# A change to a kernel

A Trainium2 kernel in raw Bass. Each change is traced through the code before it is run; then its result is given, and at the end why.

## The inputs

From the reference program:

~~~python
kernel_name = 'mk_lm_tower_d2_tok_ids512_r4_d45d56'
~~~

The reference program's inputs, by name, type and shape:

~~~text
x: int32 [16, 128]
L0_tok_E: float32 [30522, 128]
L0_tok_Wq: float32 [128, 16]
L0_tok_bq: float32 [16]
L0_tok_Wk: float32 [128, 16]
L0_tok_bk: float32 [16]
L0_tok_Wv: float32 [128, 16]
L0_tok_bv: float32 [16]
L0_tok_Wo: float32 [128, 128]
L0_tok_bo: float32 [128]
L0_tok_ln_g: float32 [128]
L0_tok_ln_b: float32 [128]
L0_tok_W1: float32 [128, 512]
L0_tok_b1: float32 [512]
L0_tok_W2: float32 [512, 128]
L0_tok_b2: float32 [128]
L0_attn_ip_w: float32 [128, 128]
L0_attn_ip_b: float32 [128]
L0_attn_fw_ln_g: float32 [2, 128]
L0_attn_fw_ln_b: float32 [2, 128]
L0_attn_fw_slow_w: float32 [2, 1544, 128]
L0_attn_fw_out_w: float32 [2, 128, 512]
L0_attn_ff_ln_g: float32 [128]
L0_attn_ff_ln_b: float32 [128]
L0_attn_ff_w1: float32 [512, 128]
L0_attn_ff_b1: float32 [512]
L0_attn_ff_w2: float32 [128, 512]
L0_attn_ff_b2: float32 [128]
L0_ffn_ln_in_g: float32 [128]
L0_ffn_ln_in_b: float32 [128]
L0_ffn_router_w: float32 [128, 16]
L0_ffn_router_b: float32 [16]
L0_ffn_ew1: float32 [16, 128, 512]
L0_ffn_eb1: float32 [16, 512]
L0_ffn_ew2: float32 [16, 512, 128]
L0_ffn_eb2: float32 [16, 128]
L0_ffn_sw1: float32 [128, 256]
L0_ffn_sb1: float32 [256]
L0_ffn_sw2: float32 [256, 128]
L0_ffn_sb2: float32 [128]
L0_ffn_ff_ln_g: float32 [128]
L0_ffn_ff_ln_b: float32 [128]
L0_ffn_ff_w1: float32 [128, 512]
L0_ffn_ff_b1: float32 [512]
L0_ffn_ff_w2: float32 [512, 128]
L0_ffn_ff_b2: float32 [128]
L1_attn_in_proj_w: float32 [3, 512, 128]
L1_attn_conv_w: float32 [3, 256, 4]
L1_attn_conv_b: float32 [3, 256]
L1_attn_x_proj_w: float32 [3, 64, 256]
L1_attn_dt_proj_w: float32 [3, 256, 32]
L1_attn_dt_proj_b: float32 [3, 256]
L1_attn_A_log: float32 [3, 256, 16]
L1_attn_D_param: float32 [3, 256]
L1_attn_out_proj_w: float32 [3, 128, 256]
L1_attn_ln_g: float32 [3, 128]
L1_attn_ln_b: float32 [3, 128]
L1_attn_lstm_w_ih: float32 [2, 256, 128]
L1_attn_lstm_w_hh: float32 [2, 256, 64]
L1_attn_lstm_b_ih: float32 [2, 256]
L1_attn_lstm_b_hh: float32 [2, 256]
L1_attn_fusion_w: float32 [128, 256]
L1_attn_fusion_b: float32 [128]
L1_ffn_gate_w: float32 [64, 128]
L1_ffn_w1: float32 [64, 128, 64]
L1_ffn_w3: float32 [64, 128, 64]
L1_ffn_w2: float32 [64, 64, 128]
L1_ffn_sw1: float32 [128, 128]
L1_ffn_sw3: float32 [128, 128]
L1_ffn_sw2: float32 [128, 128]
~~~

## The kernel

This version passes the check below. Parts that the changes do not touch are left out, as marked.

~~~python
import numpy as np
from contextlib import ExitStack
import concourse.bass as bass
from concourse import mybir
from concourse.bass import ds
FP32 = mybir.dt.float32
BF16 = mybir.dt.bfloat16
U32 = mybir.dt.uint32
ALU = mybir.AluOpType
ACT = mybir.ActivationFunctionType
AX = mybir.AxisListType
P = 128
# ... lines 13 to 30 left out
        last = nc.vector.bn_stats(stats[:, j, :], psum[:, j, :])
# ... lines 32 to 35 left out
        last = nc.vector.bn_aggr(moments[:, j, :], stats[:, j, :])
# ... lines 37 to 65 left out
def norm_scale(nc, act, dst, src, gain_bias, s, k):
    for g in range(GROUPS):
        act.wait_ge(s["xT_mm"], GROUPS * k + g + 1)
        if gain_bias is None:
            last = nc.scalar.activation(dst(g), src(g), ACT.Copy)
# ... lines 71 to 73 left out
def token_stage(nc, io, m, weights):
    LAYERS, DH, HEADS = 4, 16, 8
# ... lines 76 to 83 left out
    with ExitStack() as mem:
# ... lines 85 to 106 left out
        A = [m.bank[2 * g] for g in range(GROUPS)]
# ... lines 108 to 118 left out
        with nc.Block() as block:
# ... lines 120 to 343 left out
            def _(pe):
# ... lines 345 to 375 left out
                def attended(it):
# ... lines 377 to 380 left out
                    nc.tensor.matmul(B[g], centre[:, :], hT[:, g, :], start=True, stop=False, skip_group_check=True)
                    pe.wait_ge(s["vn_done"], n)
                    for j in range(GS):
                        last = nc.tensor.matmul(B4[g][:, j, :], v[:, g, j, :], es[:, g, j, :], start=False, stop=(j == GS - 1), skip_group_check=True)
# ... lines 385 to 459 left out
def combine_ffn_stage(nc, io, m, x):
# ... lines 461 to 463 left out
    with ExitStack() as mem:
# ... lines 465 to 479 left out
        def seqs(g):
            return slice(GS * g, GS * (g + 1))
        with nc.Block() as block:
# ... lines 483 to 533 left out
                normed(GROUPS - 1)
                finish(GROUPS - 2)
                finish(GROUPS - 1)
                dve.wait_ge(s["down_done"], GROUPS)
            @block.tensor
            def _(pe):
                pe.wait_ge(s["w_in"], 96)
                for g in range(GROUPS):
                    pe.wait_ge(s["xh_done"], g + 1)
                    if g >= 2:
                        pe.wait_ge(s["xT_done"], g - 1)
                    for j in range(GS):
                        last = nc.tensor.transpose(turn_ps[g % 2][:, j, :], n["xh"][:, g, j, :], m.ident)
                    last.then_inc(s["xT_mm"], 1)
                    pe.wait_ge(s["xT_done"], g + 1)
                    for c in range(FC):
                        if g > 0:
                            pe.wait_ge(s["up_done"], FC * (g - 1) + c + 1)
                        nc.tensor.matmul(up_ps[c], w1[:, c * P:(c + 1) * P], xT[:, g, :], start=True, stop=True).then_inc(s["up_mm"], 1)
                    if g >= 2:
                        pe.wait_ge(s["down_done"], g - 1)
                    for c in range(FC):
                        pe.wait_ge(s["up_done"], FC * g + c + 1)
                        for j in range(GS):
                            if c == 0:
                                nc.tensor.matmul(down_ps[g % 2][:, j, :], m.ones_row[0:1, 0:P], b2[:, :], start=(j == 0), stop=False, skip_group_check=True)
                            last = nc.tensor.matmul(down_ps[g % 2][:, j, :], up[:, g % 2, c, j * P:(j + 1) * P], w2[:, c, :], start=False,
                                                    stop=(c == FC - 1), skip_group_check=True)
                    last.then_inc(s["down_mm"], 1)
    close_semaphores(nc, s)
def delta_rule_stage(nc, io, m, w):
    H, DH = 8, 64
    HH = H // 2
    BLK, NB = 32, 4
    LAG = 11
    SLOTS = 4
    LAYERS = 2
    ITEMS = LAYERS * BATCH
    FC = 4
    GROUP = P // (NB * H)
    s = open_semaphores(nc, "zeroed stats_done mom_done ln_done rstd_done pair_stats pair_mom pair_ln pair_rstd xh_done xT_mm hT_done qk_mm vb_mm mx_done sub_done "
                            "eb_done ebp_done beta_done exp_done sum_done rz_done norm_done turn_mm turned a_mm a_done pt_mm pt_done v_done "
                            "blocks_out blocks_in multiplied subtracted selected inv_done inv_out xt_in0 xt_in1 xt_in2 xt_in3 "
                            "bt_mm bt_done r_mm u_done u_mm o_mm o_done out_mm out_done "
                            "xf_done tf_mm tf_done up_mm up_done down_mm ffn_done")
    xt_in = [s["xt_in%d" % k] for k in range(SLOTS)]
    with ExitStack() as mem:
        def sb(name, shape, dt=FP32):
            return mem.enter_context(nc.sbuf_tensor("fw_" + name, shape, dt))
        causal = w["causal"]
        eps = sb("eps", [P, 1])
        stats, mom = sb("stats", [P, BATCH, 6]), sb("mom", [P, BATCH, 2])
        logv, rstd = sb("logv", [P, BATCH]), sb("rstd", [P, BATCH])
        pair_stats, pair_mom = sb("pair_stats", [P, 2, 6]), sb("pair_mom", [P, ITEMS, 2, 2])
        pair_log, pair_rstd = sb("pair_log", [P, 2]), sb("pair_rstd", [P, ITEMS, 2])
        xf, xfT, up = sb("xf", [P, D]), sb("xfT", [P, P]), sb("up", [P, FC, P])
        xh, hT = sb("xh", [P, D]), sb("hT", [P, P])
        mx, zs, rz = (sb(x, [P, 2, 2 * H]) for x in ("mx", "zs", "rz"))
        eb, beta = sb("eb", [P, H]), sb("beta", [P, 2, H])
        qk = sb("qk", [P, 2, 2 * H, DH])
        qkT = sb("qkT", [P, 2, HH, P])
        A = sb("A", [P, LAG, H, P])
        PT = sb("PT", [P, LAG, H, P])
        vb = sb("vb", [P, LAG, H, DH])
        XT = sb("XT", [P, SLOTS, H, P])
        nBT = sb("nBT", [P, H, (NB - 1) * BLK])
        U = sb("U", [P, H, DH])
        OT = sb("OT", [P, HH, P])
        Z = m.zeros[:, :].rearrange("p (k t c) -> p k t c", k=2, t=BLK)
        Y = sb("Y", [P, BLK, BLK])
        tmp = sb("tmp", [P, 256])
        misc, bv, RU, BT = m.bank[0], m.bank[3], m.bank[7], m.bank[6]
        xT_ps, beta_ps, out_ps = misc[:, 0:P], misc[:, P:P + H], misc[:, 2 * P:3 * P]
        qk_ps = m.psum[:, 1:3, :].rearrange("p n (h e) -> p (n h) e", h=H)
        S = [m.bank[4 + par][:, :].rearrange("p (j c) -> p j c", j=HH) for par in range(2)]
        bv8 = bv[:, :].rearrange("p (h e) -> p h e", h=H)
        RU8 = RU[:, :].rearrange("p (h e) -> p h e", h=H)
        BT4 = BT[:, :].rearrange("p (j c) -> p j c", j=HH)
        O4 = RU[:, :].rearrange("p (j c) -> p j c", j=HH)
        tf_ps, down_ps = m.bank[2][:, 0:P], m.bank[2][:, P:2 * P]
# ... lines 614 to 619 stand in the diff
            return 0 <= e < BATCH
        def again(j):
            return BATCH <= j < ITEMS
        def pairs_until(t):
            return t - LAG if t >= LAG + 1 else 0
        with nc.Block() as block:
            @block.sync
            def _(sp):
                sp.wait_ge(m.slots_zeroed, m.slots_zeroed_count)
                sp.wait_ge(s["zeroed"], 2)
                def extract(j):
                    sp.wait_ge(s["a_done"], j + 1)
                    for i in range(NB):
                        sp.dma_start(blocks[j, i].rearrange("h a b -> a h b"),
                                     A[BLK * i:BLK * (i + 1), j % LAG, :, BLK * i:BLK * (i + 1)]).then_inc(s["blocks_out"], 16)
                def load_problems(g):
                    sp.wait_ge(s["blocks_out"], 16 * NB * GROUP * (g + 1))
                    if g >= 2:
                        sp.wait_ge(s["inv_done"], g - 1)
                    sp.dma_start(Z[:, g % 2].rearrange("p t c -> p (t c)"),
                                 blocks[GROUP * g:GROUP * (g + 1)].rearrange("j i h a b -> (j i h) (a b)")).then_inc(s["blocks_in"], 16)
                def store_inverses(g):
                    sp.wait_ge(s["inv_done"], g + 1)
                    sp.dma_start(inverses[GROUP * g:GROUP * (g + 1)].rearrange("j i h b a -> (j i h) (b a)"),
                                 Y[:, :, :].rearrange("p b a -> p (b a)")).then_inc(s["inv_out"], 16)
                    sp.wait_ge(s["inv_out"], 16 * (g + 1))
                    for j in range(GROUP * g, GROUP * (g + 1)):
                        if j >= SLOTS:
                            sp.wait_ge(s["r_mm"], j - SLOTS + 1)
                            sp.wait_ge(s["bt_mm"], 2 * (j - SLOTS) + 2)
                        for i in range(NB):
                            sp.dma_start(XT[BLK * i:BLK * (i + 1), j % SLOTS, :, BLK * i:BLK * (i + 1)],
                                         inverses[j, i].rearrange("h b a -> b h a")).then_inc(xt_in[j % SLOTS], 16)
                stores_after = {7: 0}
                stores_after.update({GROUP * g + 6: g for g in range(1, ITEMS // GROUP - 1)})
                for j in range(ITEMS):
                    extract(j)
                    if j % GROUP == GROUP - 1:
                        load_problems(j // GROUP)
                    if j in stores_after:
                        store_inverses(stores_after[j])
                store_inverses(ITEMS // GROUP - 1)
            @block.gpsimd
            def _(pool):
                nc.gpsimd.memset(eps[:, :], EPS).then_inc(s["zeroed"], 1)
                nc.gpsimd.memset(XT[:, :, :, :], 0.0).then_inc(s["zeroed"], 1)
                steps = 0
                for g in range(ITEMS // GROUP):
                    pool.wait_ge(s["blocks_in"], 16 * (g + 1))
                    z = Z[:, g % 2]
                    for u in range(1, BLK - 1):
                        rows = BLK - 1 - u
                        part = tmp[:, 0:rows * u].rearrange("p (t c) -> p t c", t=rows)
                        if steps > 0:
                            pool.wait_ge(s["subtracted"], steps)
                        nc.gpsimd.tensor_tensor(part, z[:, u + 1:BLK, u:u + 1].to_broadcast([P, rows, u]),
                                                z[:, u:u + 1, 0:u].to_broadcast([P, rows, u]), ALU.mult).then_inc(s["multiplied"], 1)
                        steps += 1
                        pool.wait_ge(s["multiplied"], steps)
                        nc.gpsimd.tensor_tensor(z[:, u + 1:BLK, 0:u], z[:, u + 1:BLK, 0:u], part, ALU.subtract).then_inc(s["subtracted"], 1)
                    pool.wait_ge(s["subtracted"], steps)
                    if g > 0:
                        pool.wait_ge(s["inv_out"], 16 * g)
                    nc.gpsimd.affine_select(out=Y[:, :, :], in_=z.rearrange("p t c -> p c t"), compare_op=ALU.is_gt, fill=0.0, base=0,
                                            pattern=[[-1, BLK], [1, BLK]], channel_multiplier=0).then_inc(s["selected"], 1)
                    pool.wait_ge(s["selected"], g + 1)
                    nc.gpsimd.memset(Y[:, :, :].rearrange("p b a -> p (b a)")[:, 0:BLK * BLK:BLK + 1], -1.0).then_inc(s["inv_done"], 1)
            @block.scalar
            def _(act):
                nc.scalar.preload_act_table_set("natural_log_exp_and_others")
                act.wait_ge(w["loaded"], w["loads"])
                act.wait_ge(s["zeroed"], 1)
                def roots(k, seqs):
                    act.wait_ge(s["mom_done"], k + 1)
                    nc.scalar.activation(logv[:, seqs], mom[:, seqs, 1], ACT.Ln, bias=eps[:, 0:1]).then_inc(s["ln_done"], 1)
                    act.wait_ge(s["ln_done"], k + 1)
                    nc.scalar.activation(rstd[:, seqs], logv[:, seqs], ACT.Exp, scale=-0.5).then_inc(s["rstd_done"], 1)
                def pair_roots(t, count):
                    act.wait_ge(s["pair_mom"], count)
                    nc.scalar.activation(pair_log[:, :], pair_mom[:, t % ITEMS, :, 1], ACT.Ln, bias=eps[:, 0:1]).then_inc(s["pair_ln"], 1)
                    act.wait_ge(s["pair_ln"], count)
                    nc.scalar.activation(pair_rstd[:, t % ITEMS, :], pair_log[:, :], ACT.Exp, scale=-0.5).then_inc(s["pair_rstd"], 1)
                def hidden(j):
                    act.wait_ge(s["xT_mm"], j + 1)
# ... lines 704 to 710 stand in the diff
                        act.wait_ge(s["u_mm"], 3 * j)
                    for i in range(1, NB):
                        last = nc.scalar.activation(nBT[0:BLK * i, HH * half:HH * (half + 1), BLK * (i - 1):BLK * i],
                                                    BT4[0:BLK * i, :, BLK * i:BLK * (i + 1)], ACT.Copy)
                    last.then_inc(s["bt_done"], 1)
                roots(0, slice(0, GROUP))
                hidden(0)
                roots(1, slice(GROUP, BATCH))
                for t in TURNS:
                    f, b, n, e = t, t - LAG, t - LAG + 1, t - LAG - 1
                    if feeds(e) or again(f + 2):
                        pair_roots(t, pairs_until(t))
                    if front(b):
                        for i in (1, 2):
                            act.wait_ge(s["u_mm"], 3 * b + i)
                            rows_of_u(i)
                    if front(f - 1):
                        act.wait_ge(s["turn_mm"], f)
                        if f > 1:
                            act.wait_ge(s["pt_mm"], f - 1)
                        for k in range(2):
                            last = nc.scalar.activation(qkT[:, k], S[k], ACT.Copy)
                        last.then_inc(s["turned"], 1)
                    if front(b):
                        act.wait_ge(s["u_mm"], 3 * b + 3)
                        rows_of_u(3)
                    if front(f):
                        act.wait_ge(s["vb_mm"], f + 1)
                        if f > 0:
                            act.wait_ge(s["ebp_done"], f)
                        nc.scalar.activation(eb[:, :], beta_ps, ACT.Exp, scale=-1.0).then_inc(s["eb_done"], 1)
                        act.wait_ge(s["sub_done"], f + 1)
                        nc.scalar.activation(qk[:, f % 2], qk[:, f % 2], ACT.Exp).then_inc(s["exp_done"], 1)
                    if feeds(e):
                        act.wait_ge(s["tf_mm"], e + 1)
                        nc.scalar.activation(xfT[:, :], tf_ps, ACT.Identity, bias=w["ffn_gb"][:, 1:2],
                                             scale=w["ffn_gb"][:, 0:1]).then_inc(s["tf_done"], 1)
                    if front(n):
                        links(0, n)
                    if front(b):
                        act.wait_ge(s["o_mm"], b + 1)
                        if b > 0:
                            act.wait_ge(s["out_mm"], b)
                        nc.scalar.activation(OT[:, :, :], O4, ACT.Copy).then_inc(s["o_done"], 1)
                    if front(f + 1):
                        hidden(f + 1)
                    if feeds(e):
                        act.wait_ge(s["up_mm"], e + 1)
                        for c in range(FC):
                            last = nc.scalar.activation(up[:, c, :], up_ps[:, c, :], ACT.Relu, bias=w["b1"][:, c:c + 1])
                        last.then_inc(s["up_done"], 1)
                    if front(n):
                        links(1, n)
                        act.wait_ge(s["r_mm"], n + 1)
                        if n > 0:
                            act.wait_ge(s["o_mm"], n)
                        rows_of_u(0)
            @block.vector
            def _(dve):
                dve.wait_ge(w["loaded"], w["loads"])
                def statistics(k, seqs):
                    for j in seqs:
                        last = nc.vector.bn_stats(stats[:, j, :], m.res[:, j, :])
                    last.then_inc(s["stats_done"], 1)
                    dve.wait_ge(s["stats_done"], k + 1)
                    for j in seqs:
                        last = nc.vector.bn_aggr(mom[:, j, :], stats[:, j, :])
                    last.then_inc(s["mom_done"], 1)
                def pair_statistics(t, count):
                    for k, j in enumerate((t - LAG - 1, t + 2 - BATCH)):
                        if 0 <= j < BATCH:
                            dve.wait_ge((s["out_done"], s["ffn_done"])[k], j + 1)
                            last = nc.vector.bn_stats(pair_stats[:, k, :], m.res[:, j, :])
                    last.then_inc(s["pair_stats"], 1)
                    dve.wait_ge(s["pair_stats"], count)
                    if count >= 3:
                        dve.wait_ge(s["pair_ln"], count - 1)
                    for k, j in enumerate((t - LAG - 1, t + 2 - BATCH)):
                        if 0 <= j < BATCH:
                            last = nc.vector.bn_aggr(pair_mom[:, t % ITEMS, k, :], pair_stats[:, k, :])
# ... lines 791 to 803 left out
                def value(j):
                    dve.wait_ge(s["vb_mm"], j + 1)
                    dve.wait_ge(s["beta_done"], j + 1)
                    if j >= LAG:
                        dve.wait_ge(s["r_mm"], j - LAG + 1)
                    nc.vector.scalar_tensor_tensor(out=vb[:, j % LAG], in0=bv8, scalar=-1.0, in1=beta[:, j % 2, :].unsqueeze(2).to_broadcast([P, H, DH]),
# ... lines 810 to 813 left out
                for t in TURNS:
                    f, b, e = t, t - LAG, t - LAG - 1
# ... lines 816 to 821 left out
                    if front(f):
# ... lines 823 to 828 left out
                        nc.vector.tensor_tensor(qk[:, x], qk_ps, mx[:, x, :].unsqueeze(2).to_broadcast([P, 2 * H, DH]),
# ... lines 830 to 843 left out
                    if front(f - 1):
                        j = f - 1
                        dve.wait_ge(s["a_mm"], j + 1)
                        if j >= LAG:
                            dve.wait_ge(s["bt_mm"], 2 * (j - LAG) + 2)
                            dve.wait_ge(s["blocks_out"], 16 * NB * GROUP * ((j - LAG) // GROUP + 1))
                        dve.wait_ge(s["beta_done"], j + 1)
                        for par in range(2):
                            last = nc.vector.tensor_tensor(A[:, j % LAG, par:H:2, :], S[par],
                                                           beta[:, j % 2, par:H:2].unsqueeze(2).to_broadcast([P, HH, P]), ALU.mult)
                        last.then_inc(s["a_done"], 1)
                    if front(f):
                        dve.wait_ge(s["sum_done"], f + 1)
                        nc.vector.reciprocal(rz[:, x, :], zs[:, x, :]).then_inc(s["rz_done"], 1)
                        dve.wait_ge(s["rz_done"], f + 1)
                        nc.vector.tensor_tensor(qk[:, x], qk[:, x], rz[:, x, :].unsqueeze(2).to_broadcast([P, 2 * H, DH]),
                                                ALU.mult).then_inc(s["norm_done"], 1)
                    if front(f - 1):
                        j = f - 1
                        dve.wait_ge(s["pt_mm"], j + 1)
                        if j >= LAG:
                            dve.wait_ge(s["o_mm"], j - LAG + 1)
                        for par in range(2):
                            last = nc.vector.tensor_tensor(PT[:, j % LAG, par:H:2, :], S[par],
                                                           causal[:, :].unsqueeze(1).to_broadcast([P, HH, P]), ALU.mult)
                        last.then_inc(s["pt_done"], 1)
                    if front(b):
                        dve.wait_ge(s["out_mm"], b + 1)
                        to = m.res if b < BATCH else m.h
                        nc.vector.tensor_tensor(to[:, b % BATCH, :], out_ps, to[:, b % BATCH, :], ALU.add).then_inc(s["out_done"], 1)
                    if feeds(e):
                        dve.wait_ge(s["down_mm"], e + 1)
                        nc.vector.tensor_tensor(m.res[:, e, :], down_ps, m.res[:, e, :], ALU.add).then_inc(s["ffn_done"], 1)
                dve.wait_ge(s["out_done"], ITEMS)
            @block.tensor
            def _(pe):
                pe.wait_ge(w["loaded"], w["loads"])
                def turn_hidden(j):
                    pe.wait_ge(s["xh_done"], j + 1)
                    if j > 0:
                        pe.wait_ge(s["eb_done"], j)
                    nc.tensor.transpose(xT_ps, xh[:, :], m.ident).then_inc(s["xT_mm"], 1)
                def queries_keys(j):
                    pe.wait_ge(s["hT_done"], j + 1)
                    if j > 0:
                        pe.wait_ge(s["sub_done"], j)
                    if feeds(j - LAG - 2):
                        pe.wait_ge(s["ffn_done"], j - LAG - 1)
                    wqkv = w["qkv"][j // BATCH]
                    for k in range(2):
                        last = nc.tensor.matmul(m.bank[1 + k][:, :], hT[:, :], wqkv[:, k, :], start=True, stop=True)
                    last.then_inc(s["qk_mm"], 1)
                def values_beta(j):
                    if j > 0:
                        pe.wait_ge(s["v_done"], j)
                    nc.tensor.matmul(beta_ps, hT[:, :], w["beta"][j // BATCH][:, :], start=True, stop=True)
                    nc.tensor.matmul(bv[:, :], hT[:, :], w["qkv"][j // BATCH][:, 2, :], start=True, stop=True).then_inc(s["vb_mm"], 1)
                def turn_queries_keys(j):
                    pe.wait_ge(s["norm_done"], j + 1)
                    if j > 0:
                        pe.wait_ge(s["pt_done"], j)
                    for k in range(2):
                        for h in range(HH):
                            last = nc.tensor.transpose(S[k][:, h, :], qk[:, j % 2, H * k + 2 * h:H * k + 2 * h + 2, :].rearrange("p h e -> p (h e)"), m.ident)
                    last.then_inc(s["turn_mm"], 1)
                def scores(k, sem):
                    for h in range(H):
                        lo = DH * (h % 2)
                        last = nc.tensor.matmul(S[h % 2][:, h // 2, :], qkT[lo:lo + DH, 1, h // 2, :], qkT[lo:lo + DH, k, h // 2, :], start=True, stop=True)
                    last.then_inc(sem, 1)
                def links(half, j):
                    if 2 * j + half > 0:
                        pe.wait_ge(s["bt_done"], 2 * j + half)
                    if half == 0:
                        pe.wait_ge(xt_in[j % SLOTS], 16 * NB * (j // SLOTS + 1))
                    for h in range(HH * half, HH * (half + 1)):
                        last = nc.tensor.matmul(BT4[:, h % HH, :], A[:, j % LAG, h, :], XT[:, j % SLOTS, h, :], start=True, stop=True)
                    last.then_inc(s["bt_mm"], 1)
                def right_side(j):
                    if j > 0:
                        pe.wait_ge(s["o_done"], j)
# ... lines 925 to 940 stand in the diff
                    for h in range(H):
                        lo = DH * (h % 2)
                        last = nc.tensor.matmul(O4[lo:lo + DH, h // 2, :], U[:, h, :], PT[:, j % LAG, h, :], start=True, stop=True)
                    last.then_inc(s["o_mm"], 1)
                def output(j):
                    pe.wait_ge(s["o_done"], j + 1)
                    if j > 0:
                        pe.wait_ge(s["out_done"], j)
                    if j >= BATCH:
                        nc.tensor.matmul(out_ps, m.ident, m.res[:, j - BATCH, :], start=True, stop=False)
                    for h in range(HH):
                        last = nc.tensor.matmul(out_ps, OT[:, h, :], w["out"][j // BATCH][:, h, :], start=(h == 0 and j < BATCH), stop=(h == HH - 1))
                    last.then_inc(s["out_mm"], 1)
                def feed_turn(j):
                    pe.wait_ge(s["xf_done"], j + 1)
                    pe.wait_ge(s["sub_done"], j + LAG + 2)
                    nc.tensor.transpose(tf_ps, xf[:, :], m.ident).then_inc(s["tf_mm"], 1)
                def feed_up(j):
                    pe.wait_ge(s["tf_done"], j + 1)
                    for c in range(FC):
                        last = nc.tensor.matmul(up_ps[:, c, :], w["w1"][:, c * P:(c + 1) * P], xfT[:, :], start=True, stop=True)
                    last.then_inc(s["up_mm"], 1)
                def feed_down(j):
                    pe.wait_ge(s["up_done"], j + 1)
                    nc.tensor.matmul(down_ps, m.ones_row[0:1, 0:P], w["b2"][:, :], start=True, stop=False)
                    for c in range(FC):
                        last = nc.tensor.matmul(down_ps, up[:, c, :], w["w2"][:, c, :], start=False, stop=(c == FC - 1))
                    last.then_inc(s["down_mm"], 1)
                turn_hidden(0)
                for t in TURNS:
                    f, b, n, e = t, t - LAG, t - LAG + 1, t - LAG - 1
                    if front(b):
                        block_row(1, b)
                    if front(f):
                        queries_keys(f)
                    if front(b):
                        block_row(2, b)
                    if front(f - 1):
                        turn_queries_keys(f - 1)
                    if front(b):
                        block_row(3, b)
                    if front(f):
                        if b > 0:
                            pe.wait_ge(s["out_done"], b)
                        values_beta(f)
                    if feeds(e):
                        feed_turn(e)
                    if front(n):
                        links(0, n)
                    if front(f - 1):
                        pe.wait_ge(s["turned"], f)
                        scores(1, s["a_mm"])
                    if feeds(e):
                        feed_up(e)
                    if front(b):
                        read_out(b)
                    if front(f + 1):
                        turn_hidden(f + 1)
                    if front(n):
                        links(1, n)
                    if front(f - 1):
                        pe.wait_ge(s["a_done"], f)
                        scores(0, s["pt_mm"])
                    if feeds(e):
                        feed_down(e)
                    if front(n):
                        right_side(n)
                    if front(b):
                        if front(f + 1):
                            pe.wait_ge(s["hT_done"], f + 2)
                        output(b)
    close_semaphores(nc, s)
def token_attention_stage(nc, io, m):
    with ExitStack() as mem:
        def sb(name, shape, dt=FP32):
            return mem.enter_context(nc.sbuf_tensor("aw_" + name, shape, dt))
        m.res = sb("res", [P, BATCH, D])
        w = dict(gb=[sb("gb%d" % k, [P, 2]) for k in range(2)], qkv=[sb("qkv%d" % k, [P, 3, 512]) for k in range(2)],
                 beta=[sb("beta%d" % k, [P, 8]) for k in range(2)], out=[sb("out%d" % k, [P, 4, D]) for k in range(2)],
                 causal=sb("causal", [P, P]), ffn_gb=sb("ffn_gb", [P, 2]), w1=sb("w1", [P, 512]), b1=sb("b1", [P, 4]),
# ... lines 1021 to 1035 left out
DIN, NSTATE, NTAPS, DTR = 256, 16, 4, 32
HALVES = DIN // P
GATES, HD = 4, 64
# ... lines 1039 to 1051 left out
def mamba_front_stage(nc, io, m, z, r, layer):
    first = layer == 0
    s = open_semaphores(nc, "which_in w_in made scaled bias_done cleared out_mm stats_done mom_done var_done root_done shift_done xh_done xT_mm xT_done "
                            "in_mm gate_done taps conv_done u_done dbl_mm rows_done hi_done rest_done mid_done split_done rows_out dt_mm x_done abs_done "
                            "e_done w_done ln_done a_exp a_done diff_done masked_done t_done dt_done dtu_done")
    with ExitStack() as mem:
# ... lines 1058 to 1065 left out
        rows = m.zeros[0:2 * DTR, :].rearrange("p (g t) -> p g t", g=GROUPS)
# ... lines 1067 to 1070 left out
        def cols(g):
            return slice(g * GT, (g + 1) * GT)
        def source(g):
            return m.h[:, GS * g:GS * (g + 1), :] if first else rows_ps[g % 2]
        with nc.Block() as block:
            @block.sync
            def _(sp):
# ... lines 1078 to 1082 left out
                for g in range(GROUPS):
                    sp.wait_ge(s["rows_done"], g + 1)
                    sp.dma_start(io["c_rows"][layer][:, cols(g)], rows[DTR + NSTATE:2 * DTR, g, :]).then_inc(s["rows_out"], 16)
# ... lines 1086 to 1104 left out
            def _(act):
# ... lines 1106 to 1113 left out
                def turned(g):
                    act.wait_ge(s["xT_mm"], g + 1)
                    if first:
                        nc.scalar.activation(m.xT[:, g, :], m.bank[g % 2], ACT.Copy).then_inc(s["xT_done"], 1)
# ... lines 1118 to 1123 left out
                def channels(g):
                    act.wait_ge(s["conv_done"], g + 1)
                    nc.scalar.activation(z["u"][:, :, cols(g)], conv[:, g % 2].rearrange("p f j c -> p f (j c)"), ACT.Silu).then_inc(s["u_done"], 1)
                def projected(g):
                    act.wait_ge(s["dbl_mm"], g + 1)
                    nc.scalar.activation(rows[:, g, :], dbl_ps[0:2 * DTR, :], ACT.Copy).then_inc(s["rows_done"], 1)
                    nc.scalar.activation(z["bc"][32:64, g, :], dbl_ps[32:64, :], ACT.Copy).then_inc(s["hi_done"], 1)
# ... lines 1131 to 1181 left out
            def _(dve):
# ... lines 1183 to 1198 left out
                def convolve(g):
                    dve.wait_ge(s["in_mm"], 4 * g + HALVES)
                    if g >= 2:
                        dve.wait_ge(s["u_done"], g - 1)
# ... lines 1203 to 1278 left out
            def _(pe):
                def output(g):
# ... lines 1281 to 1284 left out
                    for j in range(GS):
                        at = slice(g * GT + j * P, g * GT + (j + 1) * P)
# ... lines 1287 to 1309 left out
                def project(g):
                    pe.wait_ge(s["u_done"], g + 1)
# ... lines 1312 to 1316 left out
                def step_in(g, f):
# ... lines 1318 to 1320 left out
                    nc.tensor.matmul(dt_ps, z["dw"][:, f * P:(f + 1) * P], rows[0:DTR, g, :], start=True, stop=True).then_inc(s["dt_mm"], 1)
# ... lines 1322 to 1353 left out
def mamba_scan_stage(nc, io, m, z, r, layer):
# ... lines 1355 to 1363 left out
    with ExitStack() as mem:
# ... lines 1365 to 1386 left out
        def turn(k):
            c = k // NSTATE
            return c, slice(c * GT, (c + 1) * GT), k % NSTATE
        with nc.Block() as block:
# ... lines 1391 to 1421 left out
            def _(act):
# ... lines 1423 to 1428 left out
                def copy_b(k):
# ... lines 1430 to 1432 left out
                    nc.scalar.activation(b_sb[:, k % 2, :], rest_ps, ACT.Copy).then_inc(s["b_copied"], 1)
                def gate_input(i):
# ... lines 1435 to 1437 left out
                    for d in range(2):
                        half = slice(HD * d, HD * (d + 1))
# ... lines 1440 to 1444 left out
                nc.scalar.activation(decay4[:, :, :, 0:1].rearrange("p f b o -> p (f b) o"),
                                     z["dt"][:, 0, 0:HALVES * GS].unsqueeze(2), ACT.Copy, scale=0.0)
                if lstm:
                    nc.scalar.activation(cell_ps, r["cell"][:, :], ACT.Copy).then_inc(s["cell_set"], 1)
# ... lines 1449 to 1466 left out
                if lstm:
                    act.wait_ge(s["hidden_done"], TURNS)
                    nc.scalar.activation(r["cell"][:, :], cell_ps, ACT.Copy).then_inc(s["cell_kept"], 1)
                    act.wait_ge(s["cell_kept"], 1)
            @block.vector
            def _(dve):
# ... lines 1473 to 1476 left out
                def finish(c):
                    dve.wait_ge(s["y_mm"], NSTATE * (c + 1))
                    cols = slice(c * GT, (c + 1) * GT)
# ... lines 1480 to 1506 left out
            def _(pe):
# ... lines 1508 to 1517 left out
                def skip_path(c):
# ... lines 1519 to 1522 left out
                    for f in range(HALVES):
                        last = nc.tensor.matmul(y_ps[:, f, :], diag[:, f, :], z["u"][:, f, c * GT:(c + 1) * GT], start=True, stop=False, skip_group_check=True)
                    last.then_inc(s["du_mm"], 1)
                def accumulate(k, f):
# ... lines 1527 to 1531 left out
                    last = nc.tensor.matmul(y_ps[:, f, :], m.ident, hc[:, k % 2, f, :], start=False, stop=(n == NSTATE - 1), skip_group_check=True)
                    if f == HALVES - 1:
                        last.then_inc(s["y_mm"], 1)
                def lstm_step(k):
# ... lines 1536 to 1539 left out
                    nc.tensor.matmul(step_ps, m.ident, r["pre"][:, first_step + k, :, :].rearrange("p q b -> p (q b)"),
                                     start=True, stop=False, skip_group_check=True)
                    for q in range(GATES):
                        for d in range(2):
                            rows = slice(HD * d, HD * (d + 1))
                            last = nc.tensor.matmul(step_ps[rows, q * BATCH:(q + 1) * BATCH], r["whh"][rows, q, rows], hs[rows, first_step + k, :],
                                                    start=False, stop=(q == GATES - 1), skip_group_check=True)
# ... lines 1547 to 1554 left out
                def lstm_cell(k):
                    pe.wait_ge(s["parts_done"], k + 1)
                    nc.tensor.matmul(cell_ps, half_ident[:, :], parts[:, BATCH:2 * BATCH], start=True, stop=False, skip_group_check=True)
                    nc.tensor.matmul(cell_ps, m.ident, parts[:, 0:BATCH], start=False, stop=True, skip_group_check=True).then_inc(s["cell_mm"], 1)
# ... lines 1559 to 1610 left out
def routing_buffers(sb, tag, experts):
    n = BATCH
    return dict(
        E=experts, scores=sb(tag + "_scores", [P, n, experts]), top=sb(tag + "_top", [P, n, 8]),
        index=sb(tag + "_index", [P, n, 8], U32), indexf=sb(tag + "_indexf", [P, 2, n]),
        chosen=[sb(tag + "_chosen%d" % k, [P, n, experts]) for k in range(2)], both=sb(tag + "_both", [P, n, experts]),
        before=sb(tag + "_before", [P, n + 1, experts]), place=sb(tag + "_place", [P, n, experts]),
# ... lines 1618 to 1622 left out
        last = nc.vector.max(out=r["top"][:, b, :], in_=r["scores"][:, b, :])
# ... lines 1624 to 1626 left out
        last = nc.vector.max_index(r["index"][:, b, :], r["top"][:, b, :], r["scores"][:, b, :])
# ... lines 1628 to 1632 left out
        last = nc.vector.tensor_tensor(r["chosen"][k][:, :, :], r["iota"][:, :].unsqueeze(1).to_broadcast([P, n, E]),
                                       r["indexf"][:, k, :].unsqueeze(2).to_broadcast([P, n, E]), ALU.is_equal)
# ... lines 1635 to 1637 left out
    nc.vector.tensor_tensor(r["both"][:, :, :], r["chosen"][0][:, :, :], r["chosen"][1][:, :, :], ALU.add).then_inc(s["both_done"], 1)
# ... lines 1639 to 1641 left out
        nc.vector.tensor_tensor(r["before"][:, b + 1, :], r["before"][:, b, :], r["both"][:, b, :], ALU.add).then_inc(s["before_done"], 1)
def count_earlier(nc, pe, r, dst, s):
    pe.wait_ge(s["before_done"], BATCH + 1)
    for b in range(BATCH):
        nc.tensor.matmul(dst[:, b, :], r["earlier"][:, :], r["both"][:, b, :], start=True, stop=False, skip_group_check=True)
        last = nc.tensor.matmul(dst[:, b, :], r["ones"][:, :], r["before"][:, b, :], start=False, stop=True, skip_group_check=True)
# ... lines 1648 to 1677 left out
def combine_store_stage(nc, io, m, x):
    s = open_semaphores(nc, "first_done second_done stored")
    with ExitStack() as mem:
        ys = mem.enter_context(nc.sbuf_tensor("c2_y", [P, 2, BATCH, D], FP32))
        with nc.Block() as block:
# ... lines 1683 to 1691 left out
            def _(sp):
                for g in range(GROUPS):
                    sp.wait_ge(s["second_done"], g + 1)
                    seqs = slice(GS * g, GS * (g + 1))
# ... lines 1696 to 1742 left out
def mixture1_route_stage(nc, io, m, x):
    s = open_semaphores(nc, ROUTE_SEMS + "w_in logit_mm max_done shift_done exp_done sum_done rz_done gate_done tiles_mm tiles_done ends_done "
                            "base_done place_done slot_done te_done weights_done comb_done combT_mm combT_done bias_mm bias_done up_mm up_done down_mm down_done")
    with ExitStack() as mem:
# ... lines 1747 to 1760 left out
        tiles, ends, base = sb("r1_tiles", [P, E1]), sb("r1_ends", [P, E1]), sb("r1_base", [P, E1])
# ... lines 1762 to 1774 left out
        with nc.Block() as block:
# ... lines 1776 to 1798 left out
            def _(dve):
# ... lines 1800 to 1832 left out
                nc.vector.tensor_tensor(r["place"][:, :, :], small, over_b(base[:, :]), ALU.add).then_inc(s["place_done"], 1)
                dve.wait_ge(s["place_done"], 1)
                pick(nc, dve, r, r["place"][:, :, :], s, 0)
# ... lines 1836 to 1856 left out
            def _(pe):
                pe.wait_ge(s["w_in"], 176)
                for t in range(BATCH):
                    nc.tensor.matmul(small[:, t, :], m.ones_row[0:1, 0:P], b[:, :], start=True, stop=False, skip_group_check=True)
                    last = nc.tensor.matmul(small[:, t, :], x["hT"][:, t // GS, t % GS * P:(t % GS + 1) * P], w[:, :], start=False, stop=True,
                                            skip_group_check=True)
# ... lines 1863 to 2019 left out
def closing_route_stage(nc, io, m, z, r, x):
    E = E2
# ... lines 2022 to 2026 left out
    with ExitStack() as mem:
# ... lines 2028 to 2031 left out
        iota, earlier, ones = sb("iota", [P, E]), sb("earlier", [P, P]), sb("ones", [P, P])
# ... lines 2033 to 2042 left out
        both, before = sb("both", [P, BATCH, E]), sb("before", [P, BATCH + 1, E])
# ... lines 2044 to 2046 left out
        A = [m.bank[2 * g] for g in range(GROUPS)]
# ... lines 2048 to 2051 left out
        place = [k[:, GS * E:2 * GS * E].rearrange("p (j e) -> p j e", j=GS) for k in A]
        bias_ps = B[GROUPS - 1][:, 0:D]
        by_seq = m.lstmT[:, :].rearrange("p (b t) -> p b t", b=BATCH)
        def seqs(g):
            return slice(GS * g, GS * (g + 1))
        def cols(g):
            return slice(GT * g, GT * (g + 1))
        with nc.Block() as block:
# ... lines 2060 to 2084 left out
            def _(act):
                def lstm_rows(g):
                    nc.scalar.activation(by_seq[0:HD, seqs(g), :], r["hs"][0:HD, 1:P + 1, seqs(g)].rearrange("p t b -> p b t"), ACT.Copy, scale=0.5)
                    nc.scalar.activation(by_seq[HD:P, seqs(g), ::-1], r["hs"][HD:P, 1:P + 1, seqs(g)].rearrange("p t b -> p b t"), ACT.Copy,
# ... lines 2089 to 2107 left out
                def turned(g):
                    act.wait_ge(s["xT_mm"], g + 1)
                    nc.scalar.activation(hT[:, g, :], B[g], ACT.Copy).then_inc(s["hT_done"], 1)
# ... lines 2111 to 2149 left out
            def _(dve):
# ... lines 2151 to 2200 left out
                def pick(g):
                    dve.wait_ge(s["count_mm"], g + 1)
                    for k in range(2):
                        if g > 0:
                            dve.wait_ge(s["picked"], 2 * (g - 1) + k + 1)
                        nc.vector.tensor_tensor(product[:, k], chosen[k][:, seqs(g), :], place[g], ALU.mult).then_inc(s["product_done"], 1)
# ... lines 2207 to 2315 left out
            def _(pe):
# ... lines 2317 to 2342 left out
                def count(g):
                    pe.wait_ge(s["both_done"], g + 1)
                    pe.wait_ge(s["before_done"], GS * (g + 1))
                    nc.tensor.matmul(place[g], earlier[:, :], both[:, seqs(g), :], start=True, stop=False)
                    nc.tensor.matmul(place[g], ones[:, :], before[:, seqs(g), :], start=False, stop=True).then_inc(s["count_mm"], 1)
# ... lines 2348 to 2518 left out
def program(nc, io):
    with ExitStack() as mem:
        m = Model()
        m.psum = mem.enter_context(nc.psum_tensor("psum", [P, 8, 512], FP32))
        m.bank = [m.psum[:, i, :] for i in range(8)]
# ... lines 2524 to 2529 left out
        m.zeros = mem.enter_context(nc.sbuf_tensor("zeros", [P, 16 * D], FP32))
# ... lines 2531 to 2541 left out
def rows(a):
    a = np.asarray(a)
    return a.reshape(-1, P, a.shape[-1]).transpose(1, 0, 2)
def layouts(i):
# ... lines 2546 to 2563 left out
    o["L0_tok_W1"] = rows(i["L0_tok_W1"].T)
    o["L0_tok_W2"] = rows(i["L0_tok_W2"])
# ... lines 2566 to 2573 left out
    o["L0_attn_ff_w2"] = rows(i["L0_attn_ff_w2"].T)
# ... lines 2575 to 2598 left out
    o["L1_attn_fusion_w"] = rows(i["L1_attn_fusion_w"].T)
# ... lines 2600 to 2606 left out
    for n in ("sw2", "ff_w2"):
        o["L0_ffn_" + n] = rows(i["L0_ffn_" + n])
# ... lines 2609 to 2638 left out
~~~

## The check

Each version is built for the chip and then run in the instruction-level simulator with its race detector on. The run must end, and the outputs must be finite and agree with the reference within bounds. A version can fail by a data race, a semaphore race, a deadlock, NaN or inf, wrong values, a read of memory that it has not written, or a refusal by the build. The simulator fills memory that was never written with NaN and refuses most reads of bytes that still belong to an earlier tile.

## Change 1, to the kernel above

~~~diff
--- before.py
+++ after.py
@@ -614,6 +614,9 @@
         up_ps = m.bank[1][:, :].rearrange("p (c t) -> p c t", c=FC)
         blocks, inverses = io["fw_blocks"], io["fw_inverses"]
         TURNS = range(ITEMS + LAG)
+        def place(i, r):
+            g = (i + r) % NB
+            return slice(BLK * g, BLK * (g + 1))
         def front(j):
             return 0 <= j < ITEMS
         def feeds(e):
@@ -704,7 +707,9 @@
                     gb = w["gb"][j // BATCH]
                     nc.scalar.activation(hT[:, :], xT_ps, ACT.Identity, bias=gb[:, 1:2], scale=gb[:, 0:1]).then_inc(s["hT_done"], 1)
                 def rows_of_u(i):
-                    nc.scalar.activation(U[BLK * i:BLK * (i + 1), :, :], RU8[BLK * i:BLK * (i + 1)], ACT.Copy).then_inc(s["u_done"], 1)
+                    for r in range(HH):
+                        last = nc.scalar.activation(U[BLK * i:BLK * (i + 1), 2 * r:2 * r + 2, :], RU8[place(i, r), 2 * r:2 * r + 2, :], ACT.Copy)
+                    last.then_inc(s["u_done"], 1)
                 def links(half, j):
                     act.wait_ge(s["bt_mm"], 2 * j + half + 1)
                     if half == 0 and j > 0:
@@ -925,16 +930,18 @@
                     for h in range(H):
                         for i in range(NB):
                             rows = slice(BLK * i, BLK * (i + 1))
-                            last = nc.tensor.matmul(RU8[rows, h, :], XT[rows, j % SLOTS, h, rows], vb[rows, j % LAG, h, :], start=(h == 0),
+                            last = nc.tensor.matmul(RU8[place(i, h // 2), h, :], XT[rows, j % SLOTS, h, rows], vb[rows, j % LAG, h, :], start=(h == 0),
                                                     stop=False, skip_group_check=True)
                     last.then_inc(s["r_mm"], 1)
                 def block_row(i, j):
                     pe.wait_ge(s["u_done"], NB * j + i)
                     if i == 1:
                         pe.wait_ge(s["bt_done"], 2 * j + 2)
-                    for h in range(H):
-                        last = nc.tensor.matmul(RU8[BLK * i:BLK * (i + 1), h, :], nBT[0:BLK * i, h, BLK * (i - 1):BLK * i], U[0:BLK * i, h, :],
-                                                start=False, stop=(i == NB - 1 and h == H - 1), skip_group_check=True)
+                    for q in range(2):
+                        for r in range(HH):
+                            h = 2 * r + q
+                            last = nc.tensor.matmul(RU8[place(i, r), h, :], nBT[0:BLK * i, h, BLK * (i - 1):BLK * i], U[0:BLK * i, h, :],
+                                                    start=False, stop=(i == NB - 1 and h == H - 1), skip_group_check=True)
                     last.then_inc(s["u_mm"], 1)
                 def read_out(j):
                     pe.wait_ge(s["u_done"], NB * j + NB)
~~~

### Trace

**Step 1. The diff, hunk by hunk.**
- Hunk 1 adds `place(i, r)`, the 32-partition slice of quadrant `(i + r) % NB`, with `BLK, NB = 32, 4`. It is defined beside `front` and `feeds`.
- Hunk 2 (scalar) changes `rows_of_u(i)` from one copy of `RU8[BLK * i:...]` into `U[BLK * i:...]` to four copies, r = 0..3. Each takes heads 2r and 2r+1 from `RU8[place(i, r), ...]`. `u_done` is raised once, on the last copy. RU is `m.bank[7]`.
- Hunk 3a (tensor, `right_side`) moves the output of head h, block i from quadrant i to quadrant `(i + h // 2) % 4` of bank 7. Operands and flags stay.
- Hunk 3b (tensor, `block_row`) moves the output to `place(i, r)` and reorders heads as q outer, r inner, h = 2r + q.

**Step 2. Do all writers and readers agree on the new address?**
`right_side` puts (i, h) at `place(i, h // 2)`. `block_row` uses h = 2r + q with q in {0, 1}, so h // 2 = r and the address is `place(i, r)`. `rows_of_u` reads heads 2r and 2r+1 at `place(i, r)`. For i = 3, h = 5, r = 2, the quadrant is (3+2) % 4 = 1 in all three. For fixed h the map i → (i + r) % 4 is a bijection, so no two blocks share a cell. `place` is a closure in the enclosing function, defined before the engine blocks. The values land consistently, and U keeps its old layout for `read_out`.

**Step 3. Do the `start` flags still clear the right bits?**
The loop is h outer, i inner, with `start=(h == 0)`. At h = 0, r = 0, so i = 0, 1, 2, 3 start quadrants 0, 1, 2, 3, and every quadrant of bank 7 is cleared once. h = 1 writes columns 64..127 of quadrants 0..3 without start. h = 2 (r = 1) writes columns 128..191 of quadrants 1, 2, 3, 0. Each finds its bits clear and overwrites. The PSUM page of the Trainium skill says start clears the bank over the quadrants written, and a later write onto clear bits overwrites. `block_row(i)` then writes `place(i, r)`, where only (i, h) set those columns in that quadrant, so it accumulates on the right partial. `stop` falls on h = 7, which is q = 1, r = 3, the last trip. Accumulation holds as arithmetic.

**Step 4. Is the scalar side ordered and legal?**
For block j, `rows_of_u(0)` follows `act.wait_ge(s["r_mm"], n + 1)`. It reads quadrants 0, 1, 2, 3 for r = 0..3. The tensor engine next touches bank 7 in `block_row(1, j)`, behind `pe.wait_ge(s["u_done"], NB * j + i)`: for j = 0, u_done ≥ 1. The count is unchanged: one increment per call, four per j. `rows_of_u(1)` follows `u_mm >= 3b + 1`, and `block_row(2)` needs u_done ≥ 4j + 2. At j = 5, `block_row(3)` needs 23, reached after `rows_of_u(2)`. `read_out` needs 4j + 4. So tensor writes and scalar reads of bank 7 alternate, even though each now spans all quadrants.
The four copies write disjoint columns of U, and the scalar queue is strict FIFO, so the last copy's increment covers the others. Each copy's input starts at a 32-multiple partition and so does the output, for r = 1..3 at another one; each operand carries its own start address. No illegal operand appears.

**Step 5. Does `block_row` put two row tiles into one quadrant?**
The stationary operand is `nBT[0:BLK * i, ...]` and the moving one `U[0:BLK * i, ...]`; both begin at partition 0 for every h. For i = 1 the row tile starts at 0, and outputs go r = 0..3 to quadrants 1, 2, 3, 0, then again for q = 1. For i = 2, K = 64 from 0; for i = 3, K = 96 from 0. Within one call all matmuls share one row position and differ only by column tile. The PSUM page allows different column tiles in one bank at once. Two calls are separated by u_done, which itself needs the earlier call's u_mm. This hunk closes on the operand slices.

**Step 6. Does `right_side` put two row tiles into one quadrant?**
The operands are `XT[rows, ...]` and `vb[rows, ...]` with `rows = slice(BLK * i, BLK * (i + 1))`: K = 32, row tile 32i. Before the change the output was `RU8[rows, h, :]`, so row tile i always fed quadrant i, and a quadrant of bank 7 had a single row tile as its writer. After the change, in issue order (row tile → quadrant):
- h = 0: 0→0, 1→1, 2→2, 3→3
- h = 1: 0→0, 1→1, 2→2, 3→3
- h = 2: 0→1, 1→2, 2→3, 3→0
- h = 3: 0→1, 1→2, 2→3, 3→0
- h = 4: 0→2, 1→3, 2→0, 3→1
- h = 6: 0→3, 1→0, 2→1, 3→2

At the h = 1 to h = 2 seam, matmul (h=1, i=1) from row tile 1 writes quadrant 1, and three instructions later (h=2, i=0) from row tile 0 writes quadrant 1 of the same bank. Similarly (h=1, i=3) and (h=2, i=2) meet in quadrant 3. The same happens at the seams 3→4 and 5→6.

**Step 7. Does anything order those pairs?**
No wait stands inside the loop; the only increment is `last.then_inc(s["r_mm"], 1)` after all 32. Queue order remains. The TensorE page states that small tiles at different positions run concurrently, with starts about 4 ns apart, while each output streams 64 columns here. Matmuls begin and end in program order, but that does not stop overlap in between. The PSUM page warns that different row tiles may not access the same bank at once, that software must synchronise them, and that two such writes into one bank × quadrant raise a collision at four or more fp32 columns. Here there are 64 columns of fp32. Disjoint columns do not help, as the rule is per bank × quadrant.
The neighbouring code keeps clear of this: `scores` feeds row tiles 0 and 64 into separate banks through `S[h % 2]`, and `lstm_step` pairs row half d with output half d. The changed `right_side` breaks that separation from its first call, `right_side(0)` at t = 10.

**Step 8. Remaining places.**
`read_out` writes `O4[lo:lo + DH, ...]` with K = 128 after u_done ≥ 4j + 4, and `right_side(j)` follows o_done ≥ j; unaffected. No semaphore total changes, so no deadlock is introduced. No new buffer is allocated.

**Step 9. Weighing.**
The layout, flags and cross-engine waits hold together, so wrong values, NaN and a hang look unlikely. The one fault found is in `right_side`: unordered writes from different row tiles into one bank × quadrant, present at every j. The forecast is a PSUM bank conflict reported as a race. The remaining doubt is whether the detector follows two writes on the same tensor queue.

Verdict before the run: it fails with a data race (chance of passing: 30 in 100).

### Result

The version failed with a data race.

~~~text
PsumBankConflict: PSUM bank conflict (core 0): PE WRITE(psum) and the earlier PE WRITE(psum) both use PSUM bank 7, partitions 32-63, and nothing orders them: the earlier instruction is PE instruction #653 and engine PE is only synchronized with PE instructions through #634. PSUM collision: two Tensor Engine matmuls from different row tiles (stationary operands at SBUF partitions 32 and 0, tiling mode 32x32) write the same PSUM bank quadrant (partitions 32-63 and 32-63) without ordering. The PE array runs different row tiles of one tiling mode concurrently; on trn2 this is NRT error 1004 (PSUM_COLLISION) at 4 or more fp32 columns per matmul and silently wrong sums at 1-2 columns.
Prior Instruction I-6184 :  PE Matmult out=[dt.float32@psum_set+134720:[[4096, 32], [1, 64]]] in=[dt.float32@fw_vb_set+180288:[[5632, 32], [1, 64]], dt.float32@fw_XT_set+131232:[[4096, 32], [1, 32]]] start_tensor_calc=False stop_tensor_calc=False tile_size=(32, 32) tile_position=(32, 32) 
Current Instruction I-6187 :  PE Matmult out=[dt.float32@psum_set+134784:[[4096, 32], [1, 64]]] in=[dt.float32@fw_vb_set+128:[[5632, 32], [1, 64]], dt.float32@fw_XT_set+256:[[4096, 32], [1, 32]]] start_tensor_calc=False stop_tensor_calc=False tile_size=(32, 32) tile_position=(0, 32) 
~~~

## Trying a fix

Steps 6 and 7 found it: I-6184, stationary at partition 32, is (h=1, i=1) of `right_side(0)`; I-6187, stationary at 0, is (h=2, i=0). Both write bank 7, partitions 32-63, unordered. The repair must give every writer of a quadrant the same row tile.

~~~diff
--- before.py
+++ after.py
@@ -931,5 +931,5 @@
                         for i in range(NB):
                             rows = slice(BLK * i, BLK * (i + 1))
-                            last = nc.tensor.matmul(RU8[place(i, h // 2), h, :], XT[rows, j % SLOTS, h, rows], vb[rows, j % LAG, h, :], start=(h == 0),
+                            last = nc.tensor.matmul(RU8[place(i, h // 2), h, :], XT[:, j % SLOTS, h, rows], vb[:, j % LAG, h, :], start=(h == 0),
                                                     stop=False, skip_group_check=True)
                     last.then_inc(s["r_mm"], 1)
~~~

All 32 matmuls now start at partition 0 with K = 128, so only column tiles differ. `XT` is zeroed and the loads fill only its diagonal blocks, so the added rows contribute zero while `vb` is finite. `links` already reads these full columns behind the same waits. Rotation, flags and counts stay. The remaining risk is a conflict hidden in the rotated scalar reads, but `u_done`, `u_mm` and `r_mm` alternate the engines there. Chance of passing: 91 in 100.

The patched version passed the check.

The run confirms that the patched version passes the check; it was not run on a chip. The patch cures the fault with no added wait and keeps the whole rotation. It gives up the separate row tiles of `right_side`. "The repair must give every writer of a quadrant the same row tile" is too strong: a semaphore wait between the clashing row tiles would also do. No other printed place needs mending.

## Why change 1 failed

The deciding rule is on the Trainium skill's PSUM page: different row tiles of one tiling mode may not write one bank × quadrant unsynchronised, and queue order is not enough. Before the change, `RU8[rows, h, :]` gave each quadrant a single row tile within `right_side`, which kept these lines safe. A chip would be harmed: the page measures error 1004 at four or more fp32 columns, and each output here has 64.

The trace in hindsight. The forecast was right, and by the real cause. Step 6 decided it: its table of row tile against quadrant named the reported pair. Step 7 added that nothing orders the two. Step 6's "a quadrant of bank 7 had a single row tile as its writer" holds only within `right_side`: `block_row(1, j)` already wrote quadrant 1 from partition 0, but behind the `u_done` wait. Recounted: the first call at t = 10, the count of 23 for `block_row(3)` at j = 5, and the bijection in step 2 all hold. Step 9's doubt, whether the detector follows two writes on one tensor queue, is settled: it does. Step 5's clearance of `block_row` fits the patched version, which leaves those lines as they were. The runs showed no second fault.

To carry over. When a change moves matmul outputs to other PSUM quadrants, list for each matmul the start partition and row count of its operands and its output quadrant: two different row tiles of one tiling mode writing one bank × quadrant need a wait or an explicit drain between them, even on the one tensor queue and at disjoint columns.
